# Rescheduling the attention-to-expert transition: bias fold, tile table, expert-weight prefetch, activation warm-up and scatter/transpose ordering

A Trainium2 kernel in raw Bass, reviewed for correctness before it was run.

## The reference

~~~python
import numpy as np
import jax
import jax.numpy as jnp
def _softmax(x, axis=-1):
    return jax.nn.softmax(x, axis=axis)
def _gelu(x):
    return jax.nn.gelu(x, approximate=True)
def _silu(x):
    return jax.nn.silu(x)
def _sigmoid(x):
    return jax.nn.sigmoid(x)
def _layernorm(x, axis=-1, eps=1e-05):
    m = jnp.mean(x, axis=axis, keepdims=True)
    v = jnp.var(x, axis=axis, keepdims=True)
    return (x - m) / jnp.sqrt(v + eps)
def _scatter_add(tgt, idx, src, axis=0):
    return tgt.at[idx].add(src)
def _segment_sum(src, seg, n):
    return jax.ops.segment_sum(src, seg, n)
kernel_name = 'mk_early_fusion_d1_tok_img512_r4_ea23ac'
def setup_inputs(seed: int=0):
    np.random.seed(seed)
    _w = jnp.asarray
    def _rec_inputs():
        import jax
        import jax.numpy as jnp
        _rk = jax.random.key(seed)
        x = -0.000356955 + 1 * jax.random.normal(jax.random.fold_in(_rk, 1), (32, 3, 224, 224), jnp.float32)
        txt = 0.0185972 + 1.43333 * jax.random.normal(jax.random.fold_in(_rk, 2), (32, 77, 128), jnp.float32)
        return (x, txt)
    x, txt = _rec_inputs()
    def _L0_tok_setup():
        import jax, jax.numpy as jnp
        import numpy as np
        key = jax.random.key(seed)
        k1, k2, k3 = jax.random.split(key, 3)
        B, C, H, W = (128, 3, 224, 224)
        E, p = (128, 16)
        K = C * p * p
        img = jax.random.normal(k1, (B, C, H, W), dtype=jnp.float32)
        w = jax.random.normal(k2, (E, K), dtype=jnp.float32) * (1.0 / np.sqrt(K))
        b = jax.random.normal(k3, (E,), dtype=jnp.float32)
        return {'img': img, 'w': w, 'b': b, 'patch_size': p}
    _L0_tok_all = _L0_tok_setup()
    _L0_tok_in = {k: v for k, v in _L0_tok_all.items() if k in ('w', 'b')}
    del _L0_tok_all
    def _L0_attn_setup():
        import jax, jax.numpy as jnp
        import numpy as np
        CHUNK = 64
        THETA = 10000.0
        def rope2d(x):
            b, h, n, d = x.shape
            pad = -n % CHUNK
            if pad:
                x = jnp.pad(x, ((0, 0), (0, 0), (0, pad), (0, 0)))
            c = (n + pad) // CHUNK
            x = x.reshape(b, h, c, CHUNK, d)
            inv = 1.0 / THETA ** (jnp.arange(0, d, 4, dtype=jnp.float32) / d)
            fl = jnp.arange(CHUNK, dtype=jnp.float32)[:, None] * inv[None, :]
            cos_l, sin_l = (jnp.cos(fl), jnp.sin(fl))
            fc = jnp.arange(c, dtype=jnp.float32)[:, None] * inv[None, :]
            cos_c, sin_c = (jnp.cos(fc)[:, None, :], jnp.sin(fc)[:, None, :])
            x1, x2, x3, x4 = jnp.split(x, 4, axis=-1)
            r1 = x1 * cos_l - x2 * sin_l
            r2 = x1 * sin_l + x2 * cos_l
            r3 = x3 * cos_c - x4 * sin_c
            r4 = x3 * sin_c + x4 * cos_c
            out = jnp.concatenate([r1, r2, r3, r4], axis=-1).reshape(b, h, c * CHUNK, d)
            return out[:, :, :n]
        key = jax.random.key(seed)
        ks = jax.random.split(key, 6)
        dim, heads = (128, 8)
        b, n = (2, 512)
        s = 0.02
        return {'x': jax.random.normal(ks[0], (b, n, dim), dtype=jnp.float32), 'w_qkv': jax.random.normal(ks[1], (3 * dim, dim), dtype=jnp.float32) * s, 'b_qkv': jnp.zeros((3 * dim,), dtype=jnp.float32), 'w_pre': jax.random.normal(ks[2], (heads, heads), dtype=jnp.float32) * 0.3, 'w_post': jax.random.normal(ks[3], (heads, heads), dtype=jnp.float32) * 0.3, 'w_out': jax.random.normal(ks[4], (dim, dim), dtype=jnp.float32) * s, 'b_out': jnp.zeros((dim,), dtype=jnp.float32)}
    _L0_attn_all = _L0_attn_setup()
    _L0_attn_in = {k: v for k, v in _L0_attn_all.items() if k in ('w_qkv', 'b_qkv', 'w_pre', 'w_post', 'w_out', 'b_out')}
    del _L0_attn_all
    def _L0_ffn_setup():
        import jax, jax.numpy as jnp
        import numpy as np
        EPS = 1e-05
        TOP_K = 2
        def layer_norm(x, g, b):
            m = x.mean(-1, keepdims=True)
            v = ((x - m) ** 2).mean(-1, keepdims=True)
            return (x - m) / jnp.sqrt(v + EPS) * g + b
        key = jax.random.key(seed)
        ks = jax.random.split(key, 8)
        B, S, D, E, H = (8, 128, 128, 8, 512)
        x = jax.random.normal(ks[0], (B, S, D), dtype=jnp.float32)
        Wg = jax.random.normal(ks[1], (D, E), dtype=jnp.float32) * 0.02
        W1 = jax.random.normal(ks[2], (E, D, H), dtype=jnp.float32) * 0.02
        b1 = jnp.zeros((E, H), dtype=jnp.float32)
        W2 = jax.random.normal(ks[3], (E, H, D), dtype=jnp.float32) * 0.02
        b2 = jnp.zeros((E, D), dtype=jnp.float32)
        ln_g = jnp.ones((D,), dtype=jnp.float32)
        ln_b = jnp.zeros((D,), dtype=jnp.float32)
        out_g = jnp.ones((D,), dtype=jnp.float32)
        out_b = jnp.zeros((D,), dtype=jnp.float32)
        return {'x': x, 'Wg': Wg, 'W1': W1, 'b1': b1, 'W2': W2, 'b2': b2, 'ln_g': ln_g, 'ln_b': ln_b, 'out_g': out_g, 'out_b': out_b}
    _L0_ffn_all = _L0_ffn_setup()
    _L0_ffn_in = {k: v for k, v in _L0_ffn_all.items() if k in ('Wg', 'W1', 'b1', 'W2', 'b2', 'ln_g', 'ln_b', 'out_g', 'out_b')}
    del _L0_ffn_all
    return {'x': x, 'txt': txt, 'L0_tok_w': _L0_tok_in['w'], 'L0_tok_b': _L0_tok_in['b'], 'L0_attn_w_qkv': _L0_attn_in['w_qkv'], 'L0_attn_b_qkv': _L0_attn_in['b_qkv'], 'L0_attn_w_pre': _L0_attn_in['w_pre'], 'L0_attn_w_post': _L0_attn_in['w_post'], 'L0_attn_w_out': _L0_attn_in['w_out'], 'L0_attn_b_out': _L0_attn_in['b_out'], 'L0_ffn_Wg': _L0_ffn_in['Wg'], 'L0_ffn_W1': _L0_ffn_in['W1'], 'L0_ffn_b1': _L0_ffn_in['b1'], 'L0_ffn_W2': _L0_ffn_in['W2'], 'L0_ffn_b2': _L0_ffn_in['b2'], 'L0_ffn_ln_g': _L0_ffn_in['ln_g'], 'L0_ffn_ln_b': _L0_ffn_in['ln_b'], 'L0_ffn_out_g': _L0_ffn_in['out_g'], 'L0_ffn_out_b': _L0_ffn_in['out_b']}
def reference(x, txt, L0_tok_w, L0_tok_b, L0_attn_w_qkv, L0_attn_b_qkv, L0_attn_w_pre, L0_attn_w_post, L0_attn_w_out, L0_attn_b_out, L0_ffn_Wg, L0_ffn_W1, L0_ffn_b1, L0_ffn_W2, L0_ffn_b2, L0_ffn_ln_g, L0_ffn_ln_b, L0_ffn_out_g, L0_ffn_out_b):
    import jax
    import jax.numpy as jnp
    def _L0_tok_ref(img, w, b, patch_size):
        import jax, jax.numpy as jnp
        import numpy as np
        B, C, H, W = img.shape
        p = patch_size
        Hp, Wp = (H // p, W // p)
        S = Hp * Wp
        patches = img.reshape(B, C, Hp, p, Wp, p)
        patches = patches.transpose(0, 2, 4, 1, 3, 5).reshape(B, S, C * p * p)
        out = jnp.einsum('bsk,ek->bse', patches, w) + b
        return out
    def _L0_attn_ref(x, w_qkv, b_qkv, w_pre, w_post, w_out, b_out):
        import jax, jax.numpy as jnp
        import numpy as np
        CHUNK = 64
        THETA = 10000.0
        def rope2d(x):
            b, h, n, d = x.shape
            pad = -n % CHUNK
            if pad:
                x = jnp.pad(x, ((0, 0), (0, 0), (0, pad), (0, 0)))
            c = (n + pad) // CHUNK
            x = x.reshape(b, h, c, CHUNK, d)
            inv = 1.0 / THETA ** (jnp.arange(0, d, 4, dtype=jnp.float32) / d)
            fl = jnp.arange(CHUNK, dtype=jnp.float32)[:, None] * inv[None, :]
            cos_l, sin_l = (jnp.cos(fl), jnp.sin(fl))
            fc = jnp.arange(c, dtype=jnp.float32)[:, None] * inv[None, :]
            cos_c, sin_c = (jnp.cos(fc)[:, None, :], jnp.sin(fc)[:, None, :])
            x1, x2, x3, x4 = jnp.split(x, 4, axis=-1)
            r1 = x1 * cos_l - x2 * sin_l
            r2 = x1 * sin_l + x2 * cos_l
            r3 = x3 * cos_c - x4 * sin_c
            r4 = x3 * sin_c + x4 * cos_c
            out = jnp.concatenate([r1, r2, r3, r4], axis=-1).reshape(b, h, c * CHUNK, d)
            return out[:, :, :n]
        b, n, dim = x.shape
        heads = w_pre.shape[0]
        d = dim // heads
        scale = d ** (-0.5)
        qkv = x @ w_qkv.T + b_qkv
        q, k, v = jnp.split(qkv, 3, axis=-1)
        def to_heads(t):
            return t.reshape(b, n, heads, d).transpose(0, 2, 1, 3)
        q, k, v = (to_heads(q), to_heads(k), to_heads(v))
        q = rope2d(q)
        k = rope2d(k)
        logits = jnp.einsum('bhid,bhjd->bhij', q, k) * scale
        logits = jnp.einsum('bhij,gh->bgij', logits, w_pre)
        attn = jax.nn.softmax(logits, axis=-1)
        attn = jnp.einsum('bhij,gh->bgij', attn, w_post)
        out = jnp.einsum('bhij,bhjd->bhid', attn, v)
        out = out.transpose(0, 2, 1, 3).reshape(b, n, dim)
        return out @ w_out.T + b_out
    def _L0_ffn_ref(x, Wg, W1, b1, W2, b2, ln_g, ln_b, out_g, out_b):
        import jax, jax.numpy as jnp
        import numpy as np
        EPS = 1e-05
        TOP_K = 2
        def layer_norm(x, g, b):
            m = x.mean(-1, keepdims=True)
            v = ((x - m) ** 2).mean(-1, keepdims=True)
            return (x - m) / jnp.sqrt(v + EPS) * g + b
        xn = layer_norm(x, ln_g, ln_b)
        logits = jnp.einsum('bsd,de->bse', xn, Wg)
        probs = jax.nn.softmax(logits, axis=-1)
        top_p, top_i = jax.lax.top_k(probs, TOP_K)
        conf = top_p / top_p.sum(-1, keepdims=True)
        h = jax.nn.gelu(jnp.einsum('bsd,edh->bseh', xn, W1) + b1)
        o = jnp.einsum('bseh,ehd->bsed', h, W2) + b2
        sel = jnp.take_along_axis(o, top_i[..., None], axis=2)
        combined = jnp.einsum('bskd,bsk->bsd', sel, conf)
        return layer_norm(x + combined, out_g, out_b)
    h = _L0_tok_ref(x, L0_tok_w, L0_tok_b, 16)
    h = jnp.concatenate([h, txt], axis=1)
    h = h + _L0_attn_ref(_layernorm(h, axis=-1), L0_attn_w_qkv, L0_attn_b_qkv, L0_attn_w_pre, L0_attn_w_post, L0_attn_w_out, L0_attn_b_out)
    h = h + _L0_ffn_ref(_layernorm(h, axis=-1), L0_ffn_Wg, L0_ffn_W1, L0_ffn_b1, L0_ffn_W2, L0_ffn_b2, L0_ffn_ln_g, L0_ffn_ln_b, L0_ffn_out_g, L0_ffn_out_b)
    return h
_drawn_inputs = setup_inputs
def setup_inputs(seed=0):
    import zlib
    import numpy as np
    out = dict(_drawn_inputs(seed))
    spreads = {'L0_attn_b_qkv': (0.0, 0.57),
     'L0_attn_b_out': (0.0, 0.1),
     'L0_ffn_b1': (0.0, 0.8),
     'L0_ffn_b2': (0.0, 0.282),
     'L0_ffn_ln_g': (1.0, 0.6),
     'L0_ffn_ln_b': (0.0, 0.7),
     'L0_ffn_out_g': (1.0, 0.2),
     'L0_ffn_out_b': (0.0, 0.1)}
    factors = {'L0_attn_w_qkv': 3.04,
     'L0_attn_w_pre': 8.0,
     'L0_attn_w_post': 2.973,
     'L0_ffn_W1': 3.331,
     'L0_ffn_W2': 3.109}
    for name, (base, spread) in spreads.items():
        noise = np.random.default_rng([zlib.crc32(name.encode()), seed]).standard_normal(out[name].shape)
        drawn = base * np.exp(spread * noise) if base else spread * noise
        out[name] = jnp.asarray(drawn.astype(out[name].dtype))
    for name, factor in factors.items():
        out[name] = (out[name] * factor).astype(out[name].dtype)
    return out
~~~

## The kernel before

This version passed the check below.

Parts that the change does not touch are left out, as marked.

~~~python
import numpy as np
import concourse.bass as bass
from concourse import mybir
from contextlib import ExitStack
B, C, IMG, P16 = 32, 3, 224, 16
HP = IMG // P16
TXT, D, NH, DH = 77, 128, 8, 16
NE, FH = 8, 512
NPATCH = HP * HP
N = NPATCH + TXT
R = NPATCH // 2
NT = 3
NV = N + N % 2
NP = NT * R
FULL = N // 128
RT = N - FULL * 128
NR = 2
HR = NH // NR
RM = HR * RT
MQ = FULL * 128
NU = NH + 1
NW = N + N % 2
AC = NU + NR
KP = 128
QP = C * P16 * P16 // KP
FC = FH // 128
EPS = 1e-5
ROW = D + 2 * NE
TT = 256
TH = TT // 128
REGION = B * N + TT
TILES = (2 * B * N + NE * (TT - 1)) // TT
TILES += -TILES % 4
DUMMY = NE * REGION
EB = 4
UP = 4
UE = 8
SMALL = {
# ... lines 39 to 52 left out
    "sum_bias": (R + 1, (R,)),
    "b_1": (128, (NE * FC,)),
    "iota": (R, (NE,)),
    "consts": (R, (4, NT, NE)),
# ... lines 57 to 60 left out
def early_fusion_kernel(nc, x, txt, w_tok, w_qkvr, small_in, w1, b2, w2, rope, tail, tiota,
# ... lines 62 to 64 left out
    ALU, ACT, AX = mybir.AluOpType, mybir.ActivationFunctionType, mybir.AxisListType
    ctx = ExitStack()
    with ctx:
        def sb(name, shape, dt=f32):
            return ctx.enter_context(nc.sbuf_tensor(name, shape, dt))
        def sem(name):
            return ctx.enter_context(nc.semaphore(name))
        small = sb("small", list(small_in.shape))
        part, at = {}, 0
        for name, (rows_, shape) in SMALL.items():
# ... lines 75 to 79 left out
            at += size
        (bqk, bv, wpre, wpostc, wpost, wout, bout, btok, wgate, lng, lnb, outg, outb, idn, sumb, b1c, iot, cst, trf, own,
         fold) = (part[name] for name in SMALL)
        wtok = sb("wtok", [KP, QP, D])
# ... lines 84 to 88 left out
        xhi, xlo = (rounded_[:, 4 * FH + 2 * i * TT:4 * FH + 2 * (i + 1) * TT].rearrange("p (u n) -> p u n", u=2)
                    for i in range(2))
        w2s = sb("w2s", [128, NE * FC * D])
        b2hl = sb("b2hl", [128, NE * D], f32r)
        cosT = sb("cosT", [D, 2, NP])
# ... lines 94 to 97 left out
        BW = NE * D // 128
# ... lines 99 to 107 left out
        HB = sb("HB", [R, 2, NT, D])
# ... lines 109 to 120 left out
        QR = 4
        qs = sb("qs", [D, QR, MQ])
        qrf = sb("qrf", [D, NH, RT])
        VP = sb("VP", [128, 2, NH, FULL, D])
        VR = sb("VR", [RM, 2, NR, D])
# ... lines 126 to 128 left out
        E = sb("E", [128, EB, 2, NW])
        ER = sb("ER", [RM, 2, NW])
        EK = sb("EK", [128, NR, 2, HR, RT])
        EO = sb("EO", [RM, 2, NR, HR, RT])
        AT = sb("AT", [128, NH, FULL, N])
        ATR = sb("ATR", [RM, NR, N])
# ... lines 135 to 157 left out
        ms = sb("ms", [R, NT, NE])
        msb = sb("msb", [R, NT, NE], bf16)
        dd = sb("dd", [R, NT, NE])
        tokb = sb("tokb", [R, NT, NE])
        base = sb("base", [R, NE])
        ps_ = sb("pos", [R, NT, NE])
        sl = sb("sl", [R, 2, NT, NE])
        slu = sb("slu", [R, 2, 2, NT], u32)
        cnt = sb("cnt", [1, NE])
        cni = sb("cni", [1, 2, NE], i32)
        ntl = sb("ntl", [1, NE])
        cum = sb("cum", [1, NE])
        adr = sb("adr", [1, 3, NE])
        cmp_, cda = (stage[0:1, i, 0:TILES * NE].rearrange("p (n e) -> p n e", e=NE) for i in range(2))
        tio = sb("tio", [1, 2, TILES])
        tabf = sb("tabf", [1, 4, TILES])
        tab = sb("tab", [1, 2, TILES], u32)
        basu = sb("basu", [1, NE], u32)
        tailt = sb("tailt", [128, ROW])
        XB = arena[:, 0:UP * TH * ROW].rearrange("p (u h c) -> p u h c", u=UP, h=TH)
        b1f = sb("b1f", [128, NE * FC])
        GT = VP[:, 0].rearrange("p (a h) t d -> p a (h t d)", a=2).rearrange("p a (c n) -> p a c n", c=FC)
        cd = sb("cd", [128, UP, TH, 2])
        du = sb("du", [128, UP, TH, 1], u32)
        OT = arena[:, UP * TH * ROW:UP * TH * (ROW + D)].rearrange("p (u h d) -> p u h d", u=UP, h=TH)
        w = NT * D
        def parts(buf, count, size, at=0):
            flat = buf[:, at:at + count * size]
            return [flat[:, i * size:(i + 1) * size].rearrange("p (t d) -> p t d", t=NT) for i in range(count)]
        flat = dict(a=stage[0:R].rearrange("p a n -> p (a n)"), b=AT[0:R].rearrange("p h c n -> p (h c n)"),
                    c=VP[0:R].rearrange("p u h c d -> p (u h c d)"))
        res = parts(flat["a"], UE // 2, 2 * w) + parts(flat["b"], UE // 2, 2 * w)
        RES = [a.rearrange("p t (k d) -> p t k d", k=2) for a in res]
        H3, T3 = parts(w1hi[0:R].bitcast(f32), UE, w), parts(w1lo[0:R].bitcast(f32), UE, w)
        H3b = parts(w1hi[0:R + 1].bitcast(f32), UE, w)
        Y3, fin = parts(w2s[0:R], UE, w), parts(flat["c"], UE, w)
        nr3 = sb("nr3", [R, UE, 2, NT])
        mv3 = sb("mv3", [R, UE, NT, 2])
        rs3 = sb("rs3", [R, UE, NT])
        nm3 = sb("nm3", [R, UE, NT])
        PS = ctx.enter_context(nc.psum_tensor("PS", [128, 8, 512], f32))
        TB, ACC, MA, MB = 4, 5, 6, 7
        acc = PS[:, ACC, 0:N]
        names = """tok_weights qkv_weights small_weights w1_loaded w2_loaded setup_gpsimd setup_vector vp_rest w1_hi bv_sum bv_cols bv_ps bout_sb
            weights_rounded b1_ps b1_kept b2_zero bias_in bias_hi bias_lo bias_kept bias_loaded x0 x1 txt_loaded kept_h rest av_rest
            tok_ps xnT_ps qk_ps v_ps h0 bn1 bn2 bn3 stats1 stats2 stats3 rstd1 rstd1_steps xn xnT_sb hb rope qk_sb
            q_scaled qr vp scores_ps max exp recip probs probs_act own probsT_ps probsT_sb av_ps attn_sb proj_ps h1
            rstd2 kept_norm rstd2_steps y2 xhat x2T_ps x2T_sb gate_ps gate_sb top8 logit_gap gap_exp choice_steps masks both
            share_steps routed_cols rank_ps pos pos_steps pos_read slots scat0 scat1 table_steps table_ready ends_ready
            tails row0 row1 row2 row3 xT_ps w_sb x_hi x_lo hidden_ps gelu out_ps out_sb cols place out0
            out1 out2 out3 in0 in1 in2 in3 in4 in5 in6 in7 nr3 y3 t3 rstd3 rstd3_steps carried bias_row sum_ps res_ps c3 g3 fin st0 st1 st2 st3 st4 st5 st6 st7"""
        S = {n: sem(n) for n in names.split()}
# ... lines 210 to 216 left out
        def behind(i, u, lag, has):
            if u < lag:
                return (i - 1, u - lag + NU) if has["res"] else None
            return (i, u - lag) if has["attn"] else None
        def ahead_of(i, u, lead, has):
            if u + lead < NU:
                return (i, u + lead) if has["attn"] else None
            return (i + 1, u + lead - NU) if has["emb"] else None
        def steps(eng, step):
            def peeled(i):
                step(i, i % 2, dict(attn=i < B, emb=i < B - 1, res=1 <= i <= B, rout=i >= 2, late=i >= 3,
                                     load=i < B - 2))
            every = dict(attn=True, emb=True, res=True, rout=True, late=True, load=True)
            for i in range(4):
                peeled(i)
# ... lines 232 to 234 left out
            for i in range(B - 2, B + 2):
                peeled(i)
        def slots(eng, total, stages, by_expert=(), ring=UP):
            ahead = [a for a, _ in stages]
            def expert(t):
                return eng.value_load(tab[0:1, 0, bass.ds(t, 1)], min_val=0, max_val=NE - 1)
            def peeled(s):
                for a, stage_ in stages:
# ... lines 243 to 247 left out
            for h in range(2):
                need = {u + a for a, stage_ in stages if stage_ in by_expert for u in (2 * h, 2 * h + 1)}
                if need:
                    first, count = min(need), max(need) - min(need) + 1
                    regs = [eng.alloc_register(f"expert{h}{n}") for n in range(count)]
                    halves.append((first, regs, {first + n: bass.RuntimeValue.of_register_unchecked(
                        r, min_val=0, max_val=NE - 1) for n, r in enumerate(regs)}))
            def load_experts(h, s):
                if halves:
                    first, regs, _ = halves[h]
                    eng.reg_load(regs, tab[0:1, 0, bass.ds(s + first, len(regs))])
            load_experts(0, 2 * ring)
            with eng.Fori(2 * ring, total - 2 * ring + 1, ring) as s:
# ... lines 261 to 271 left out
        def _(sp):
# ... lines 273 to 290 left out
            def step(i, par, has):
                if has["load"]:
                    load(i + 2, par)
                if has["res"]:
                    sp.wait_ge(S["h1"], i)
                    sp.dma_start(h1_dram[i - 1], H1[:].rearrange("p t d -> p (t d)")).then_inc(S["kept_h"], 16)
# ... lines 297 to 300 left out
            sp.wait_ge(S["ends_ready"], 1)
            _, ends = nc.values_load_multi_w_load_instructions(basu[0:1, :], engines=[sp.engine], min_val=0,
                                                               max_val=DUMMY - TT)
            for row in [*ends, DUMMY]:
                sp.dma_start(routed[bass.ds(row, TT), :].rearrange("(h p) c -> p h c", h=TH),
# ... lines 306 to 310 left out
            def load_tile(t, u):
                row = sp.value_load(tab[0:1, 1, bass.ds(t, 1)], min_val=0, max_val=DUMMY)
                if not below(t, UP):
                    sp.wait_ge(S["xT_ps"], t - UP + 1)
                    sp.wait_ge(S["cols"], t - UP + 1)
                sp.dma_start(XB[:, u], routed[bass.ds(row, TT), :].rearrange("(h p) c -> p h c", h=TH)
                             ).then_inc(S[f"row{u}"], 16)
            slots(sp, TILES, [(0, load_tile)])
            sp.wait_ge(S["w_sb"], TILES)
            for p in range(UE):
                sp.dma_start(H3b[p][R:R + 1], outb[0:1].unsqueeze(1).broadcast_to([1, NT, D])
                             ).then_inc(S["bias_row"], 16)
            for u in range(UP):
                sp.wait_ge(S[f"out{u}"], 16 * TH * (TILES // UP))
            sp.wait_ge(S["kept_h"], 16 * B)
            def load_image(k, p):
                if not below(k, UE):
                    sp.wait_ge(S["fin"], k - UE + 1)
                rows = results[bass.ds(k * N, N), :]
                sp.dma_start(res[p][:, 0:2], rows[0:NPATCH, :].rearrange("(t p) w -> p t w", t=2)
                             ).then_inc(S[f"in{p}"], 16)
                sp.dma_start(res[p][0:TXT, 2], rows[NPATCH:N, :]).then_inc(S[f"in{p}"], 16)
                sp.dma_start(H3[p], h1_dram[k].rearrange("p (t d) -> p t d", t=NT)).then_inc(S[f"in{p}"], 16)
            def store(k, p):
# ... lines 335 to 337 left out
                sp.dma_start(out[k, NPATCH:N, :], fin[p][0:TXT, 2, :]).then_inc(S[f"st{p}"], 16)
            slots(sp, B, [(6, load_image), (-2, store)], ring=UE)
            for u in range(UE):
                sp.wait_ge(S[f"st{u}"], 4 * B)
        @block.gpsimd
        def _(pool):
# ... lines 344 to 448 left out
            def place(j, par):
# ... lines 450 to 460 left out
                carry_wait(par)
                g_.tensor_copy(slu[:, par], sl[:, :, :, 0]).then_inc(S["slots"], 1)
            def scatter(j, par, k):
                if k == 0:
                    pool.wait_ge(S["slots"], j + 1)
                    pool.wait_ge(S["xhat"], j + 1)
                    carry_wait(par)
                for t in range(NT):
                    rows = R if t < 2 else TXT
                    g_.indirect_dma_start(
                        out=routed, out_offset=bass.IndirectOffsetOnAxis(ap=slu[0:rows, par, k, t:t + 1], axis=0),
                        in_=xr[0:rows, par, t, :], in_offset=None).then_inc(S[f"scat{par}"], 16)
            norm1(0)
            rope_add(0, 0, 0)
            rope_add(0, 0, 1)
            pool.wait_ge(S["setup_gpsimd"], 5)
            rest_queries(0, 0)
            hb(0, 0)
            def step(i, par, has):
                for u in range(NU):
                    before = behind(i, u, 1, has)
                    if before and before[1] > 0:
                        rest_keys(*before)
                    if u == 0 and has["late"]:
                        place(i - 3, 1 - par)
                    if u == (0 if has["res"] else 7) and has["late"]:
                        scatter(i - 3, 1 - par, 0)
                    if u == (1 if has["res"] else 7) and has["late"]:
                        scatter(i - 3, 1 - par, 1)
                    if u == 3 and has["emb"]:
                        norm1(i + 1)
                    if u == 5 and has["res"]:
                        norm2(i - 1)
                    if u == 6:
                        if has["emb"]:
                            rope_add(i + 1, 1 - par, 0)
                            rest_queries(i + 1, 1 - par)
                        if has["rout"]:
                            shares(i - 2)
                    if u == 7:
                        if has["emb"]:
                            rope_add(i + 1, 1 - par, 1)
                        if has["rout"]:
                            both_masks(i - 2)
                            routed_columns(i - 2, par)
                    if u == 8 and has["emb"]:
                        hb(i + 1, 1 - par)
            steps(pool, step)
            place(B - 1, 1)
            scatter(B - 1, 1, 0)
            scatter(B - 1, 1, 1)
            def scatter_out(t, u):
                if not below(t, UP):
                    pool.wait_ge(S["carried"], t - UP + 1)
                pool.wait_ge(S["out_sb"], t + 1)
                pool.wait_ge(S["place"], t + 1)
                carry_wait(2 + u).then_inc(S["carried"], 1)
                for h in range(TH):
                    g_.indirect_dma_start(
                        out=results.rearrange("n (k d) -> (n k) d", k=2),
                        out_offset=bass.IndirectOffsetOnAxis(ap=du[:, u, h, :], axis=0), in_=OT[:, u, h, :],
                        in_offset=None, bounds_check=2 * B * N - 1, oob_is_err=False).then_inc(S[f"out{u}"], 16)
            slots(pool, TILES, [(0, scatter_out)])
            def norm3(k, p):
                pool.wait_ge(S["stats3"], k + 1)
                st = S["rstd3_steps"]
# ... lines 527 to 531 left out
                g_.tensor_tensor(nm3[:, p], nm3[:, p], rs3[:, p], ALU.mult).then_inc(S["rstd3"], 1)
            slots(pool, B, [(0, norm3)], ring=UE)
        @block.scalar
        def _(act):
# ... lines 536 to 569 left out
            def scaled(i, u):
# ... lines 571 to 578 left out
                last.then_inc(S["probs_act"], 1)
            def probsT(i, u):
                act.wait_ge(S["probsT_ps"], turn_no(i, u) + 1)
                if u == 0:
# ... lines 583 to 592 left out
            def restT(i, r):
# ... lines 594 to 596 left out
                nc.scalar.copy(ATR[:, r, :], PS[0:RM, TB, 0:N]).then_inc(S["probsT_sb"], 1)
            def attn_out(i):
                act.wait_ge(S["av_rest"], NR * (i + 1))
                if below(i, 1):
# ... lines 601 to 610 left out
            def x2_T(j):
                act.wait_ge(S["x2T_ps"], j + 1)
                if not below(j, 1):
                    act.wait_ge(S["gate_ps"], j)
                nc.scalar.activation(x2T[:], PS[:, MB, 0:NP], ACT.Identity, bias=lnb[:, 0:1], scale=lng[:, 0:1]
                                     ).then_inc(S["x2T_sb"], 1)
            def normed2(j):
                act.wait_ge(S["rstd2"], j + 1)
                if not below(j, 1):
                    act.wait_ge(S["xhat"], j)
                for t in range(NT):
                    last = nc.scalar.activation(y2[:, t, :], H1[:, t, :], ACT.Identity, bias=nr2[:, 1, t:t + 1],
                                                scale=nr2[:, 0, t:t + 1])
                last.then_inc(S["y2"], 1)
            def xhat(j, par):
                act.wait_ge(S["y2"], j + 1)
                act.wait_ge(S["rstd2_steps"], 6 * j + 6)
                if not below(j, 2):
                    act.wait_ge(S[f"scat{par}"], 48 * (j - par))
                for t in range(NT):
                    last = nc.scalar.activation(xr[:, par, t, 0:D], y2[:, t, :], ACT.Copy, scale=rr2[:, t:t + 1])
                last.then_inc(S["xhat"], 1)
            normedT(0)
            q_hi(0, 0, 0)
            q_hi(0, 0, 1)
            def step(i, par, has):
                for u in range(NU):
                    head = behind(i, u, 3, has)
                    if head:
                        probsT(*head)
                    before = behind(i, u, 1, has)
                    if before:
                        scaled(*before)
                    lead = ahead_of(i, u, 3, has)
                    if lead and lead[1] > 0:
                        q_hi(lead[0], par if u + 3 < NU else 1 - par, lead[1] - 1)
                    if has["attn"]:
                        exps(i, par, u)
                    if head and head[1] in (HR, NH):
                        restT(head[0], head[1] // HR - 1)
                    if u == 0 and has["rout"]:
                        xhat(i - 2, par)
                    if u == 1 and has["rout"]:
                        x2_T(i - 2)
                    if u == 3 and has["res"]:
                        attn_out(i - 1)
                    if u == 5 and has["rout"]:
                        act.wait_ge(S["logit_gap"], i - 1)
                        nc.scalar.activation(ed[:], dl[:], ACT.Exp).then_inc(S["gap_exp"], 1)
                    if u == 5 and has["emb"]:
                        normedT(i + 1)
                    if u == 7 and has["res"]:
                        normed2(i - 1)
            steps(act, step)
            act.wait_ge(S["b1_kept"], 1)
            def rounded(t, u):
                act.wait_ge(S["xT_ps"], t + 1)
                if not below(t, 2):
                    act.wait_ge(S["hidden_ps"], 2 * (t - 1))
                nc.scalar.copy(xhi[:, u % 2], PS[:, u % 2, 0:TT]).then_inc(S["x_hi"], 1)
            def gelu(t, u, e):
                if not below(t, 2):
                    act.wait_ge(S["out_ps"], t - 1)
                for c in range(FC):
                    if c % 2 == 0:
                        act.wait_ge(S["hidden_ps"], 2 * t + c // 2 + 1)
                    at = (c % 2) * TT
                    last = nc.scalar.activation(GT[:, u % 2, c], PS[:, 2 + 2 * (u % 2) + c // 2, at:at + TT],
                                                ACT.Gelu_apprx_tanh, bias=b1f[:, bass.ds(e * FC + c, 1)])
                    if c % 2 == 1:
                        last.then_inc(S["gelu"], 1)
            slots(act, TILES, [(2, rounded), (1, gelu)], (gelu,))
            def normed3(k, p):
                act.wait_ge(S["nr3"], k + 1)
                act.wait_ge(S[f"in{p}"], 6 * (k - p) + 48)
# ... lines 686 to 691 left out
            def scale3(k, p):
# ... lines 693 to 696 left out
                last.then_inc(S["c3"], 1)
            slots(act, B, [(0, normed3), (-1, scale3)], ring=UE)
        @block.vector
        def _(dve):
# ... lines 701 to 811 left out
            def experts(j):
# ... lines 813 to 821 left out
                if not below(j, 1):
                    dve.wait_ge(S["slots"], j)
                v.tensor_tensor(mk[:], eq[:], cst[:, 0:2], ALU.mult).then_inc(S["masks"], 1)
            def places(j):
                dve.wait_ge(S["rank_ps"], j + 1)
                if not below(j, 1):
                    dve.wait_ge(S["slots"], j)
                    dve.wait_ge(S["pos_read"], j)
                v.tensor_tensor(ps_[:], PS[0:R, MB, 0:NT * NE].rearrange("p (t e) -> p t e", t=NT),
# ... lines 831 to 842 left out
            def first_weights(a):
                dve.wait_ge(S["w1_loaded"], 32)
                v.tensor_scalar(w1hi[:, a * 2048:(a + 1) * 2048], stage[:, a, :], lng[:, 0:1], None, ALU.mult
                                ).then_inc(S["w1_hi"], 1)
                dve.wait_ge(S["w1_hi"], a + 1)
                v.scalar_tensor_tensor(w1lo[:, a * 2048:(a + 1) * 2048], stage[:, a, :], lng[:, 0:1],
                                       w1hi[:, a * 2048:(a + 1) * 2048].bitcast(f32), ALU.mult, ALU.subtract
                                       ).then_inc(S["weights_rounded"], 1)
            def step(i, par, has):
                for u in range(NU):
# ... lines 853 to 855 left out
                    if before and before[1] > 0:
                        head_probs(*before)
                    if has["attn"]:
                        head_max(i, par, u)
                    if has["emb"]:
                        if u in (6, 7):
                            rope_mul(i + 1, u - 6)
                    if u == 8 and has["emb"]:
                        values(i + 1, 1 - par, 0)
                    if u == 0 and has["attn"] and has["res"]:
                        values(i, par, 1)
                    if u == 2 and has["attn"]:
                        own_keys(i, par)
                    if u in (3, 5) and below(i, 1):
                        first_weights(u // 4)
                    if has["emb"]:
                        if u == 3:
                            token_stats(i + 1)
                        if u == 4:
                            normed(i + 1)
                    if u == 5 and has["res"]:
                        residual(i - 1, 1 - par)
                    if has["rout"]:
                        if u == 3:
                            logits(i - 2)
                        if u == 4:
                            top(i - 2)
                        if u == 6:
                            experts(i - 2)
                        if u == 8:
                            places(i - 2)
            steps(dve, step)
            dve.wait_ge(S["b1_ps"], 1)
            v.tensor_tensor(b1f[:], PS[:, 0, 0:NE * FC], b1c[:], ALU.add).then_inc(S["b1_kept"], 1)
            ts = S["table_steps"]
            done = [0]
            def then(ins):
                done[0] += 1
                ins.then_inc(ts, 1)
                dve.wait_ge(ts, done[0])
            region = cst[0:1, 2, 0, :]
            dve.wait_ge(S["pos_read"], B)
            dve.wait_ge(S["w2_loaded"], 48)
            v.tensor_copy(basu[:], base[0:1, :]).then_inc(S["ends_ready"], 1)
            then(v.tensor_tensor(cnt[:], base[0:1, :], region, ALU.subtract))
            then(v.tensor_scalar(cni[:, 0], cnt[:], TT - 1.0, None, ALU.add))
            then(v.tensor_scalar(cni[:, 1], cni[:, 0], 8, None, ALU.logical_shift_right))
            then(v.tensor_copy(ntl[:], cni[:, 1]))
            then(v.tensor_copy(cum[:, 0:1], ntl[:, 0:1]))
            for e in range(1, NE):
                then(v.tensor_tensor(cum[:, e:e + 1], cum[:, e - 1:e], ntl[:, e:e + 1], ALU.add))
            then(v.tensor_tensor(adr[:, 0], cum[:], ntl[:], ALU.subtract))
            then(v.tensor_scalar(adr[:, 1], adr[:, 0], -float(TT), None, ALU.mult))
            then(v.tensor_tensor(adr[:, 2], adr[:, 1], region, ALU.add))
            then(v.tensor_tensor(adr[:, 0, 0:NE - 1], adr[:, 2, 1:NE], adr[:, 2, 0:NE - 1], ALU.subtract))
            L = NE - 1
            then(v.tensor_tensor(cmp_[:], tio[:, 0].unsqueeze(2).broadcast_to([1, TILES, NE]),
                                 cum[:].unsqueeze(1).broadcast_to([1, TILES, NE]), ALU.is_ge))
            then(v.tensor_tensor(cda[:, :, 0:L], cmp_[:, :, 0:L],
                                 adr[:, 0, 0:L].unsqueeze(1).broadcast_to([1, TILES, L]), ALU.mult))
            then(v.tensor_reduce(tabf[:, 0], cmp_[:, :, 0:L], AX.X, ALU.add))
            then(v.tensor_reduce(tabf[:, 1], cda[:, :, 0:L], AX.X, ALU.add))
            then(v.tensor_tensor(tabf[:, 1], tabf[:, 1], tio[:, 1], ALU.add))
            then(v.tensor_scalar(tabf[:, 2], tabf[:, 1], -1.0, float(DUMMY), ALU.mult, ALU.add))
            then(v.tensor_tensor(tabf[:, 3], tabf[:, 2], cmp_[:, :, L], ALU.mult))
            then(v.tensor_tensor(tabf[:, 1], tabf[:, 1], tabf[:, 3], ALU.add))
            then(v.tensor_copy(tab[:, 0], tabf[:, 0]))
            then(v.tensor_copy(tab[:, 1], tabf[:, 1]))
            v.tensor_copy(hold[0:1, 3:4], tabf[:, 0, 0:1]).then_inc(S["table_ready"], 1)
            def columns(t, u, e):
                dve.wait_ge(S[f"row{u}"], 4 * (t - u) + 16)
                if not below(t, UP):
                    dve.wait_ge(S[f"out{u}"], 16 * TH // UP * (t - u))
                v.tensor_copy(hold[:, 3:4], mhalf[:, 0:1])
                v.tensor_copy(cd[:, u].unsqueeze(3),
                              XB[:, u, :, D:ROW].rearrange("p h (k e) -> p h k e", k=2)[:, :, :, bass.ds(e, 1)]
                              ).then_inc(S["cols"], 1)
                dve.wait_ge(S["cols"], t + 1)
                v.tensor_copy(du[:, u], cd[:, u, :, 1:2]).then_inc(S["place"], 1)
            def weights(t, u, e):
                if not below(t, 2):
                    dve.wait_ge(S["hidden_ps"], 2 * (t - 1))
                v.tensor_copy(W1[:, u % 2], w1hl[:, :, bass.ds(e * FH, FH)]).then_inc(S["w_sb"], 1)
            def split(t, u):
                dve.wait_ge(S["x_hi"], t + 1)
                v.tensor_tensor(xlo[:, u % 2], PS[:, u % 2, 0:TT], xhi[:, u % 2].bitcast(f32), ALU.subtract
                                ).then_inc(S["x_lo"], 1)
            def result(t, u):
                dve.wait_ge(S["out_ps"], t + 1)
                v.tensor_tensor(OT[:, u], PS[:, 6 + u % 2, 0:TH * D].rearrange("p (h d) -> p h d", h=TH),
                                cd[:, u, :, 0:1].broadcast_to([128, TH, D]), ALU.mult).then_inc(S["out_sb"], 1)
            slots(dve, TILES, [(2, split), (2, weights), (1, columns), (0, result)], (weights, columns))
            def stats_back(k, p):
                if below(k, 1):
                    dve.wait_ge(S["kept_norm"], B)
                if not below(k, UE):
                    dve.wait_ge(S["y3"], k - UE + 1)
                v.tensor_copy(nr3[:, p], kept[:, bass.ds(k, 1)].rearrange("p a n t -> p (a n) t")
                              ).then_inc(S["nr3"], 1)
            def sum3(k, p):
                dve.wait_ge(S["sum_ps"], k + 1)
                dve.wait_ge(S["y3"], k + 1)
                v.tensor_tensor(T3[p], PS[0:R, p % 4, 0:w].rearrange("p (t d) -> p t d", t=NT), Y3[p], ALU.add
                                ).then_inc(S["t3"], 1)
            def stats3(k, p):
                dve.wait_ge(S["t3"], k + 1)
                stats(T3[p], mv3[:, p], k, S["bn3"], S["stats3"])
            def scale3(k, p):
                dve.wait_ge(S["c3"], k + 1)
                v.tensor_tensor(T3[p], T3[p], outg[:].unsqueeze(1).broadcast_to([R, NT, D]), ALU.mult
                                ).then_inc(S["g3"], 1)
            def output(k, p):
# ... lines 968 to 971 left out
                v.tensor_tensor(fin[p], T3[p], PS[0:R, 4 + p % 4, 0:w].rearrange("p (t d) -> p t d", t=NT), ALU.add
                                ).then_inc(S["fin"], 1)
            slots(dve, B, [(3, stats_back), (-2, scale3), (0, sum3), (-2, output), (0, stats3)], ring=UE)
        @block.tensor
        def _(pe):
# ... lines 977 to 1067 left out
            def proj(j):
# ... lines 1069 to 1073 left out
                last.then_inc(S["proj_ps"], 1)
            def x2T_(j, par):
                pe.wait_ge(S["xhat"], j + 1)
                if not below(j, 1):
# ... lines 1078 to 1107 left out
            xn_T(0)
            pe.wait_ge(S["qkv_weights"], 32)
            for n in range(2):
                for m in range(2):
                    qk(0, n, m)
            vproj(0)
            pe.wait_ge(S["bv_cols"], 1)
            pe.wait_ge(S["rope"], 4)
            mm(PS[0:R, MB, 0:D], bvs[:, 1:2].broadcast_to([D, R]), wout[:], start=True, stop=True
               ).then_inc(S["bv_ps"], 1)
            def shifted_bias():
                pe.wait_ge(S["exp"], 2 * NU * B)
                pe.wait_ge(S["w1_loaded"], 32)
                w1_ = stage[:].rearrange("p a n -> p (a n)")
                for n in range(NE * FC):
                    last = mm(PS[:, 0, n:n + 1], w1_[:, n * 128:(n + 1) * 128], lnb[:, 0:1], start=True, stop=True)
                last.then_inc(S["b1_ps"], 1)
            def step(i, par, has):
                emb = has["emb"]
                for u in range(NU):
                    if u == 4 and not has["attn"] and has["res"]:
                        shifted_bias()
                    head = behind(i, u, 3, has)
                    hpar = par if u >= 3 else 1 - par
                    last = behind(i, u, 4, has)
                    lpar = par if u >= 4 else 1 - par
                    if u == 3 and last:
                        weighted(last[0], lpar, last[1] - 1)
                        weighted_rest(last[0], lpar, last[1] // HR - 1)
                    if has["attn"]:
                        scores(i, par, u)
                    if head:
                        probs_T(*head)
                    if u == 8 and emb:
                        vproj(i + 1)
                    if u != 3 and last and last[1] > 0:
                        weighted(last[0], lpar, last[1] - 1)
                    if u != 3 and last and last[1] == HR:
                        weighted_rest(last[0], lpar, last[1] // HR - 1)
                    if head and head[1] in (HR, NH):
                        rest_T(head[0], hpar, head[1] // HR - 1)
                    if u == 1 and has["rout"]:
                        x2T_(i - 2, par)
                    if u == 2 and has["rout"]:
                        gate(i - 2)
                    if emb:
                        if u in (1, 2):
                            tok(i + 1, 1 - par, u - 1)
                        if u == 5:
                            xn_T(i + 1)
                        if u in (6, 7):
                            qk(i + 1, u - 6, 0)
                            qk(i + 1, u - 6, 1)
                    if u == 4 and has["res"]:
                        proj(i - 1)
                    if u == 8 and has["rout"]:
                        rank(i - 2, emb)
            steps(pe, step)
            pe.wait_ge(S["table_ready"], 1)
            pe.wait_ge(S["attn_sb"], B)
            pe.wait_ge(S["bias_loaded"], 16)
            pe.wait_ge(S["w2_loaded"], 48)
            pe.wait_ge(S["weights_rounded"], 2)
            def rowsT(t, u):
                pe.wait_ge(S[f"row{u}"], 4 * (t - u) + 16)
                if not below(t, 2):
                    pe.wait_ge(S["x_lo"], t - 1)
                for h in range(TH):
                    last = tr(PS[:, u % 2, h * 128:(h + 1) * 128], XB[:, u, h, 0:D], idn[:])
                last.then_inc(S["xT_ps"], 1)
            def hidden(t, u):
                pe.wait_ge(S["x_lo"], t + 1)
                pe.wait_ge(S["w_sb"], t + 1)
                whi, wlo = W1[:, u % 2, 0], W1[:, u % 2, 1]
                for c in range(FC):
                    if c % 2 == 0 and not below(t, 2):
                        pe.wait_ge(S["gelu"], 2 * (t - 2) + c // 2 + 1)
                    cols, at = slice(c * 128, (c + 1) * 128), (c % 2) * TT
                    o = PS[:, 2 + 2 * (u % 2) + c // 2, at:at + TT]
# ... lines 1187 to 1191 left out
            def second(t, u, e):
# ... lines 1193 to 1195 left out
                for h in range(TH):
                    o = PS[:, 6 + u % 2, h * D:(h + 1) * D]
                    for c in range(FC):
                        mm(o, GT[:, u % 2, c, h * 128:(h + 1) * 128], w2s[:, bass.ds(e * FH + c * D, D)],
                           start=(c == 0), stop=False)
                    last = mm(o, ones2[:], b2hl[:, bass.ds(e * D, D)], start=False, stop=True)
                last.then_inc(S["out_ps"], 1)
            slots(pe, TILES, [(2, rowsT), (1, hidden), (0, second)], (second,))
            def sums(k, p):
                pe.wait_ge(S[f"in{p}"], 6 * (k - p) + 48)
# ... lines 1206 to 1211 left out
            def kept_rows(k, p):
# ... lines 1213 to 1216 left out
                mm(PS[0:R, 4 + p % 4, 0:w].rearrange("p (t d) -> p t d", t=NT), sumb[:], H3b[p], start=True, stop=True
                   ).then_inc(S["res_ps"], 1)
            slots(pe, B, [(0, sums), (-1, kept_rows)], ring=UE)
def kernel(x, txt, L0_tok_w, L0_tok_b, L0_attn_w_qkv, L0_attn_b_qkv, L0_attn_w_pre, L0_attn_w_post, L0_attn_w_out,
           L0_attn_b_out, L0_ffn_Wg, L0_ffn_W1, L0_ffn_b1, L0_ffn_W2, L0_ffn_b2, L0_ffn_ln_g, L0_ffn_ln_b,
# ... lines 1222 to 1250 left out
    tail[:, D + NE:] = 4 * B * N
    tile_no = np.arange(TILES, dtype=f)
    b1 = a(L0_ffn_b1).reshape(NE, FC, 128).transpose(2, 0, 1)
    def rows(vec, count=R):
        return np.repeat(a(vec)[None, :], count, axis=0)
# ... lines 1256 to 1258 left out
    parts = {
# ... lines 1260 to 1267 left out
        "fold": np.tile(np.eye(RT, dtype=f), (HR, 1)),
# ... lines 1269 to 1274 left out
    arrays = {
        "x": patches.transpose(0, 2, 1, 3), "txt": a(txt), "w_tok": wtok, "w_qkvr": wqkv, "small": np.concatenate(small, axis=1),
        "w1": a(L0_ffn_W1).transpose(1, 0, 2).reshape(D, NE * FH),
        "b2": a(L0_ffn_b2).reshape(128, -1),
        "w2": a(L0_ffn_W2).reshape(NE * FC, 128, D).transpose(1, 0, 2).reshape(128, NE * FC * D),
        "rope": rope, "tail": tail, "tiota": np.stack([tile_no, TT * tile_no])[None],
    }
# ... lines 1282 to 1284 left out
    for name, v in arrays.items():
        v = np.ascontiguousarray(v)
        ins[f"in_{name}"] = v
        args.append(nc.dram_tensor(f"in_{name}", v.shape, mybir.dt.from_np(v.dtype), kind="ExternalInput").ap())
    for name, shape in (("routed", (DUMMY + TT, ROW)), ("results", (B * N, 2 * D)), ("h1", (B, R, NT * D))):
        args.append(nc.dram_tensor(f"dram_{name}", shape, f32).ap())
    args.append(nc.dram_tensor("dram_bias", (2, NE * D), mybir.dt.float32r).ap())
    args.append(nc.dram_tensor("out_0", (B, N, D), f32, kind="ExternalOutput").ap())
# ... lines 1293 to 1296 left out
~~~

## The change

The change shortens the serial stretch between the image loop and the expert tiles. The tensor engine computes the shifted first-layer bias after the loop, and the vector engine builds the tile table before adding that bias. The vector engine also loads the first two tiles' expert weights early, and the scalar engine runs a small gelu to bring in its activation table. Inside the loop, `attn_out`, `probsT`, `x2T_` and the last scatters move to positions meant to reduce waiting.

~~~diff
--- before.py
+++ after.py
@@ -174,8 +174,9 @@
         tab = sb("tab", [1, 2, TILES], u32)
         basu = sb("basu", [1, NE], u32)
         tailt = sb("tailt", [128, ROW])
         XB = arena[:, 0:UP * TH * ROW].rearrange("p (u h c) -> p u h c", u=UP, h=TH)
+        warm = sb("warm", [128, 1])
         b1f = sb("b1f", [128, NE * FC])
         GT = VP[:, 0].rearrange("p (a h) t d -> p a (h t d)", a=2).rearrange("p a (c n) -> p a c n", c=FC)
         cd = sb("cd", [128, UP, TH, 2])
         du = sb("du", [128, UP, TH, 1], u32)
@@ -482,11 +483,11 @@
                     if before and before[1] > 0:
                         rest_keys(*before)
                     if u == 0 and has["late"]:
                         place(i - 3, 1 - par)
-                    if u == (0 if has["res"] else 7) and has["late"]:
+                    if u == 0 and has["late"]:
                         scatter(i - 3, 1 - par, 0)
-                    if u == (1 if has["res"] else 7) and has["late"]:
+                    if u == 1 and has["late"] and has["res"]:
                         scatter(i - 3, 1 - par, 1)
                     if u == 3 and has["emb"]:
                         norm1(i + 1)
                     if u == 5 and has["res"]:
@@ -502,8 +503,10 @@
                             rope_add(i + 1, 1 - par, 1)
                         if has["rout"]:
                             both_masks(i - 2)
                             routed_columns(i - 2, par)
+                    if u == 8 and has["late"] and not has["res"]:
+                        scatter(i - 3, 1 - par, 1)
                     if u == 8 and has["emb"]:
                         hb(i + 1, 1 - par)
             steps(pool, step)
             place(B - 1, 1)
@@ -635,34 +638,37 @@
             q_hi(0, 0, 1)
             def step(i, par, has):
                 for u in range(NU):
                     head = behind(i, u, 3, has)
-                    if head:
+                    if u == 3 and has["res"]:
+                        attn_out(i - 1)
+                    if head and u != 3:
                         probsT(*head)
                     before = behind(i, u, 1, has)
                     if before:
                         scaled(*before)
                     lead = ahead_of(i, u, 3, has)
                     if lead and lead[1] > 0:
                         q_hi(lead[0], par if u + 3 < NU else 1 - par, lead[1] - 1)
+                    if head and u == 3:
+                        probsT(*head)
                     if has["attn"]:
                         exps(i, par, u)
                     if head and head[1] in (HR, NH):
                         restT(head[0], head[1] // HR - 1)
                     if u == 0 and has["rout"]:
                         xhat(i - 2, par)
                     if u == 1 and has["rout"]:
                         x2_T(i - 2)
-                    if u == 3 and has["res"]:
-                        attn_out(i - 1)
                     if u == 5 and has["rout"]:
                         act.wait_ge(S["logit_gap"], i - 1)
                         nc.scalar.activation(ed[:], dl[:], ACT.Exp).then_inc(S["gap_exp"], 1)
                     if u == 5 and has["emb"]:
                         normedT(i + 1)
                     if u == 7 and has["res"]:
                         normed2(i - 1)
             steps(act, step)
+            nc.scalar.activation(warm[:], lng[:, 0:1], ACT.Gelu_apprx_tanh)
             act.wait_ge(S["b1_kept"], 1)
             def rounded(t, u):
                 act.wait_ge(S["xT_ps"], t + 1)
                 if not below(t, 2):
@@ -884,10 +890,8 @@
                             experts(i - 2)
                         if u == 8:
                             places(i - 2)
             steps(dve, step)
-            dve.wait_ge(S["b1_ps"], 1)
-            v.tensor_tensor(b1f[:], PS[:, 0, 0:NE * FC], b1c[:], ALU.add).then_inc(S["b1_kept"], 1)
             ts = S["table_steps"]
             done = [0]
             def then(ins):
                 done[0] += 1
@@ -921,8 +925,10 @@
             then(v.tensor_tensor(tabf[:, 1], tabf[:, 1], tabf[:, 3], ALU.add))
             then(v.tensor_copy(tab[:, 0], tabf[:, 0]))
             then(v.tensor_copy(tab[:, 1], tabf[:, 1]))
             v.tensor_copy(hold[0:1, 3:4], tabf[:, 0, 0:1]).then_inc(S["table_ready"], 1)
+            dve.wait_ge(S["b1_ps"], 1)
+            v.tensor_tensor(b1f[:], PS[:, 0, 0:NE * FC], b1c[:], ALU.add).then_inc(S["b1_kept"], 1)
             def columns(t, u, e):
                 dve.wait_ge(S[f"row{u}"], 4 * (t - u) + 16)
                 if not below(t, UP):
                     dve.wait_ge(S[f"out{u}"], 16 * TH // UP * (t - u))
@@ -935,17 +941,22 @@
             def weights(t, u, e):
                 if not below(t, 2):
                     dve.wait_ge(S["hidden_ps"], 2 * (t - 1))
                 v.tensor_copy(W1[:, u % 2], w1hl[:, :, bass.ds(e * FH, FH)]).then_inc(S["w_sb"], 1)
+            for first in range(2):
+                weights(first, first, dve.value_load(tab[0:1, 0, first:first + 1], min_val=0, max_val=NE - 1))
+            def later_weights(t, u, e):
+                if not below(t, 2):
+                    weights(t, u, e)
             def split(t, u):
                 dve.wait_ge(S["x_hi"], t + 1)
                 v.tensor_tensor(xlo[:, u % 2], PS[:, u % 2, 0:TT], xhi[:, u % 2].bitcast(f32), ALU.subtract
                                 ).then_inc(S["x_lo"], 1)
             def result(t, u):
                 dve.wait_ge(S["out_ps"], t + 1)
                 v.tensor_tensor(OT[:, u], PS[:, 6 + u % 2, 0:TH * D].rearrange("p (h d) -> p h d", h=TH),
                                 cd[:, u, :, 0:1].broadcast_to([128, TH, D]), ALU.mult).then_inc(S["out_sb"], 1)
-            slots(dve, TILES, [(2, split), (2, weights), (1, columns), (0, result)], (weights, columns))
+            slots(dve, TILES, [(2, split), (2, later_weights), (1, columns), (0, result)], (later_weights, columns))
             def stats_back(k, p):
                 if below(k, 1):
                     dve.wait_ge(S["kept_norm"], B)
                 if not below(k, UE):
@@ -1124,10 +1135,8 @@
                 last.then_inc(S["b1_ps"], 1)
             def step(i, par, has):
                 emb = has["emb"]
                 for u in range(NU):
-                    if u == 4 and not has["attn"] and has["res"]:
-                        shifted_bias()
                     head = behind(i, u, 3, has)
                     hpar = par if u >= 3 else 1 - par
                     last = behind(i, u, 4, has)
                     lpar = par if u >= 4 else 1 - par
@@ -1145,10 +1154,8 @@
                     if u != 3 and last and last[1] == HR:
                         weighted_rest(last[0], lpar, last[1] // HR - 1)
                     if head and head[1] in (HR, NH):
                         rest_T(head[0], hpar, head[1] // HR - 1)
-                    if u == 1 and has["rout"]:
-                        x2T_(i - 2, par)
                     if u == 2 and has["rout"]:
                         gate(i - 2)
                     if emb:
                         if u in (1, 2):
@@ -1157,13 +1164,16 @@
                             xn_T(i + 1)
                         if u in (6, 7):
                             qk(i + 1, u - 6, 0)
                             qk(i + 1, u - 6, 1)
+                    if u == 1 and has["rout"]:
+                        x2T_(i - 2, par)
                     if u == 4 and has["res"]:
                         proj(i - 1)
                     if u == 8 and has["rout"]:
                         rank(i - 2, emb)
             steps(pe, step)
+            shifted_bias()
             pe.wait_ge(S["table_ready"], 1)
             pe.wait_ge(S["attn_sb"], B)
             pe.wait_ge(S["bias_loaded"], 16)
             pe.wait_ge(S["w2_loaded"], 48)
~~~

## The check

The check is the build for the chip, then a run in the instruction-level simulator with its race detector on. The run must end, and the outputs must be finite and agree with the reference within bounds. The ways it can end:

A. it passes
B. a data race: two accesses to the same memory (SBUF, PSUM or DRAM) that nothing orders, a PSUM bank conflict among them
C. a semaphore race: a wait that different increments can meet, or an increment or clear that is not ordered with a wait and can change what the wait sees
D. deadlock or hang: instructions wait on each other for ever, whether the build finds the cycle, the simulator stops, or the run times out
E. NaN or inf turns up in an output or on the way
F. wrong values: finite, but they differ from the reference by more than the check allows
G. a read of memory that was never written or still holds another tile's data, or an access out of bounds
H. the build refuses the kernel: no space, an operand or instruction that the hardware rules do not allow, or a check of the builder such as low-precision accumulation
I. the chip stops the program with an error

## The review, before the run

**Least trusted place: `b1_ps`, `stage` and PSUM bank 0 after `steps`.** The old `dve.wait_ge(S["b1_ps"], 1)` stood ahead of the whole table build. It ordered more than the bias add.

**1. `stage`.**
- `shifted_bias` reads all of `stage` as `w1_`: 32 matmuls with stationary operand `w1_[:, n*128:(n+1)*128]`, on all 128 partitions.
- The table scratch aliases it: `cmp_, cda = (stage[0:1, i, 0:TILES * NE]...)`.
- TILES is (17472 + 2040)//256 = 76, so each scratch covers 608 floats of partition 0.
- Each half of `stage` holds 2048 columns. `cmp_` therefore overlaps the weights for n = 0..4 and `cda` those for n = 16..20.
- Before, DVE waited for `b1_ps` and only then wrote the scratch. Now it writes `cmp_` and `cda` first and waits afterwards.
- Its visible waits before the write are `pos_read >= B`, `w2_loaded >= 48` and its own `table_steps`.
- `pos_read` leads back to `places(B-1)` and `rank_ps`. PE signals `rank_ps` in `rank(B-1)`, before the relocated `shifted_bias()`. No visible wait orders the PE reads before the DVE writes.
- Bad timing would also change the bias.

**2. PSUM bank 0.**
- The bias add reads `PS[:, 0, 0:32]`. It now follows the `table_ready` increment.
- PE waits for `table_ready`, `attn_sb`, `bias_loaded`, `w2_loaded` and `weights_rounded`. It then runs `rowsT(0, 0)`, which waits only for `row0` and skips `x_lo` because t < 2.
- That transpose writes `PS[:, 0, 0:256]`, over the columns DVE reads.
- Previously the read preceded `table_ready` in DVE order, which covered it. `b1_kept` reaches only ACT, so no visible wait holds PE back. DMA latency probably separates the two in time, but that is not an order.
- The Trainium skill's page "PSUM — Partial Sum Buffer" asks for a semaphore between engines on one bank and quadrant. This pair lost its semaphore.

**Checked and found safe.**
- The reads of bank 0 by the exponentials precede `shifted_bias`, through `exp >= 2 * NU * B`.
- There is no new cycle at the end. `shifted_bias` waits only for `exp` and `w1_loaded`, and the table does not need `b1_ps`.
- `attn_out(i-1)` at u = 3 needs `av_rest`. PE issues `weighted_rest(i-1, 1)` at the start of its u = 3, using ACT's `restT` from u = 2. At i = B there is no head at u = 3, so no `probsT` is lost.
- Moving `probsT` behind `scaled` and `q_hi` at u = 3 leaves one call per head.
- The final scatters: at i = B+1, k = 0 goes out at u = 0 and k = 1 at u = 8, once each. For j = 30, `slots >= 31` comes from the preceding `place(30)`, and `xhat >= 31` from ACT step B. Each j still adds 96 to its `scat` semaphore, as `48 * (j - par)` expects.
- `x2T_` at u = 1 now follows `tok(..., 0)`. The body of `tok` is not shown, but x2T still precedes `gate` at u = 2.
- The two early `weights` calls run after `then(v.tensor_copy(tab[:, 0], ...))` has been waited on. `later_weights` skips t < 2, so `w_sb` still totals TILES and PE's `t + 1` waits hold.
- `warm` is written by ACT alone and never read. Its source `lng` was already used by `x2_T`. Its purpose is the table switch, whose cost the Trainium skill's page "ScalarE: Activation LUTs" gives.

**Smaller doubts.** `warm` adds four bytes per partition to SBUF whose total is not visible. The two extra `value_load` calls use DVE registers. `W1` is written earlier than before, and the allocation behind it is not shown. Numerics and layouts do not change.

The run would probably reach the end with plausible timing. A detector that follows semaphores should stop at the `stage` scratch, or else at the first transpose into bank 0.

Chances: A 7%, B 82%, C 2%, D 3%, E 0.5%, F 2%, G 1%, H 2%, I 0.5%.

Forecast: B

## The result

The version failed with a data race.

~~~text
RaceCondition: Single-core race (core 0)
WRITE(stage) without proper synchronization with prior op READ(stage) which is PE instruction #3682, but this WRITE is only synchronized with PE instructions through #3681.
Prior Instruction I-8981 :  PE Matmult wait:S[w1_loaded]>=32 out=[dt.float32@PS_set:[[4096, 128], [1, 1]]] in=[dt.float32@small_set+1694:[[2594, 128], [1, 1]], dt.float32@stage_set:[[4096, 128], [1, 128]]] start_tensor_calc=True stop_tensor_calc=True tile_size=(128, 128) tile_position=(0, 0) 
Current Instruction I-5851 : DVE TensorTensor wait:S[table_steps]>=16 out=[dt.float32@stage_set:[[4096, 1], [1, 608]]] in=[dt.float32@tio_set:[[152, 1], [1, 76], [0, 8]], dt.float32@cum_set:[[8, 1], [0, 76], [1, 8]]] op=AluOpType.is_ge  update:S[table_steps]++1
~~~

## The repair

A later version passed the same check. Against the failing version:

~~~diff
--- before.py
+++ after.py
@@ -162,19 +162,20 @@
         base = sb("base", [R, NE])
         ps_ = sb("pos", [R, NT, NE])
         sl = sb("sl", [R, 2, NT, NE])
         slu = sb("slu", [R, 2, 2, NT], u32)
         cnt = sb("cnt", [1, NE])
         cni = sb("cni", [1, 2, NE], i32)
         ntl = sb("ntl", [1, NE])
         cum = sb("cum", [1, NE])
         adr = sb("adr", [1, 3, NE])
-        cmp_, cda = (stage[0:1, i, 0:TILES * NE].rearrange("p (n e) -> p n e", e=NE) for i in range(2))
+        cmp_, cda = (AT[0:1, 2 * i:2 * i + 2].rearrange("p h c n -> p (h c n)")[:, 0:TILES * NE].rearrange(
+            "p (n e) -> p n e", e=NE) for i in range(2))
         tio = sb("tio", [1, 2, TILES])
         tabf = sb("tabf", [1, 4, TILES])
         tab = sb("tab", [1, 2, TILES], u32)
         basu = sb("basu", [1, NE], u32)
         tailt = sb("tailt", [128, ROW])
         XB = arena[:, 0:UP * TH * ROW].rearrange("p (u h c) -> p u h c", u=UP, h=TH)
         warm = sb("warm", [128, 1])
         b1f = sb("b1f", [128, NE * FC])
         GT = VP[:, 0].rearrange("p (a h) t d -> p a (h t d)", a=2).rearrange("p a (c n) -> p a c n", c=FC)
@@ -1167,18 +1168,19 @@
                             qk(i + 1, u - 6, 1)
                     if u == 1 and has["rout"]:
                         x2T_(i - 2, par)
                     if u == 4 and has["res"]:
                         proj(i - 1)
                     if u == 8 and has["rout"]:
                         rank(i - 2, emb)
             steps(pe, step)
             shifted_bias()
+            pe.wait_ge(S["b1_kept"], 1)
             pe.wait_ge(S["table_ready"], 1)
             pe.wait_ge(S["attn_sb"], B)
             pe.wait_ge(S["bias_loaded"], 16)
             pe.wait_ge(S["w2_loaded"], 48)
             pe.wait_ge(S["weights_rounded"], 2)
             def rowsT(t, u):
                 pe.wait_ge(S[f"row{u}"], 4 * (t - u) + 16)
                 if not below(t, 2):
                     pe.wait_ge(S["x_lo"], t - 1)
~~~

## Which parts matter

Each of these was run through the same check:

- only the part of the repair at lines 171 to 171 (from `cmp_, cda = (stage[0:1, i, 0:TILES * NE].rearrange("p (n e) -> p n e",`) of the failing version: failed with a data race ("PsumBankConflict: PSUM bank conflict (core 0): PE WRITE(PS) and the earlier DVE READ(PS) both use PSUM bank 0, partitions 0-31, and nothing orders them: the earlier instruction is DVE instruction #2219 and engine PE is only synchronized with DVE instructions through #2218. Two engines may not access one 2048-byte PSUM bank within the same 32-partition quadrant at the same time, reads included and whether or not their bytes overlap (here partitions 0-127 on DVE and 0-127 on PE): the bank is one single-ported RAM per partition and the hardware does not arb")
- only the part of the repair at lines 1176 to 1176 (from `pe.wait_ge(S["table_ready"], 1)`) of the failing version: failed with a data race, as before

## Why

**Two moves made the reported race together.** `shifted_bias()` left u = 4 of step B and went after `steps(pe, step)`. On DVE, `dve.wait_ge(S["b1_ps"], 1)` and the bias add went from before the tile table to after `table_ready`.

**The race that was reported.**
- `shifted_bias` reads `w1_[:, n * 128:(n + 1) * 128]` out of `stage` for n = 0..31.
- The table scratch is `stage[0:1, i, 0:TILES * NE]`, with TILES * NE = 76 * 8 = 608.
- The reported read takes `stage` columns 0 to 127, so it is n = 0, the first of the 32 matmuls.
- The reported write is the `is_ge` into `cmp_`. The table steps before it number 5 up to `cum[:, 0:1]`, then 7 in the loop, then 4 on `adr`. That makes 16, which is the printed `S[table_steps]>=16`.
- The last PE signal in the printed DVE code before this write is `rank_ps`, in `places(B-1)`. `rank(B - 1)` closes the last PE step and `shifted_bias` comes next. This fits "only synchronized with PE instructions through #3681", with the n = 0 matmul as #3682.

Before the change, `b1_ps` was raised by the last matmul and waited for ahead of the table. The early place of `shifted_bias`, ahead of `rank(B - 1)` in PE order, would also have let `rank_ps` cover the reads (not run).

**The second race, behind the first.** The add reads `PS[:, 0, 0:NE * FC]`. It used to precede `table_ready` in DVE order, so PE's wait on `table_ready` covered it. Now it follows. By the code, the first PE write to bank 0 after the bias is the transpose in `rowsT(0, 0)`, and none of its printed waits lies behind the add. The run with only the scratch moved shows this conflict: DVE instruction #2219 is the reader, and PE is synchronized through #2218. That fits the add standing directly after the `table_ready` copy.

**The repair.**
- `cmp_` and `cda` move into `AT`. Each takes two heads, 2 * 2 * 273 = 1092 floats, enough for 608. The table no longer touches the weights PE reads. By its name and place `weighted`, whose body is not printed, is where PE reads `AT`; its last call comes before `rank(B - 1)`, so `rank_ps` covers those reads.
- `pe.wait_ge(S["b1_kept"], 1)` holds PE until the add has read bank 0. It closes no cycle: `b1_ps` is raised earlier in PE order, and no printed wait in the table build depends on what PE does after `shifted_bias`.

The runs show that neither part of this repair suffices alone. The scratch move alone leaves the bank conflict. The wait alone leaves a data race as before, because it holds back later PE work, while the DVE write still stands ahead of DVE's own wait. Both are cures: one ends the sharing of bytes, the other adds the missing order.

The repair leaves everything else in the change as it was: the scatters, `attn_out`, `probsT`, `x2T_`, the `warm` activation and the early `weights` calls. The repaired version passed with them, so none of them had to be undone to cure this failure. Putting the wait and the add back ahead of the table would probably also cure both races (not run).

**Not settled.** No run shows wrong bytes. The second message, as printed, gives the DVE read by number and the PE write by engine alone, so `rowsT` as the writer comes from the code.

## On a chip

Yes, if the timing allowed it: the Trainium skill's page "Trainium Architecture — The Big Picture" calls unsynchronised access to the same memory a real hazard, and on PSUM a hardware error. By the code, a late bias matmul would read comparison results or address terms in place of partition 0's weights, for all columns of expert 0 and the first 96 of expert 1 (`cmp_`), and for seven of every eight of the same columns of experts 4 and 5 (`cda[:, :, 0:L]`). Whether the table's long chain of waits would always let PE finish first is not shown.

## The review in hindsight

The review was right in letter, place and order of discovery. The deciding step was to ask what the old `b1_ps` wait had ordered besides the add: "It ordered more than the bias add." It then compared the scratch columns with the matmul slices and followed `pos_read` back to `rank_ps`, which PE raises before the moved `shifted_bias()`. That is the gap the tool printed as #3681 against #3682.

It also found the second race, in bank 0, by noting that the read had moved behind the `table_ready` increment. The run with only the scratch moved confirmed it. The moves it listed as safe were kept by the version that passed.

## What to carry to other kernels

When a wait is moved later in an engine's stream, go through every instruction it has been moved past and look for writes to buffers the other engine still reads, and reads of buffers it still writes, aliases and scratch views included. When an instruction is moved behind a semaphore increment, that increment no longer covers its reads, so check who reuses its source after waiting on that semaphore. One change can lose two orders at once: here each half of the repair, run alone, still failed.
